# A change to a kernel

A Trainium2 kernel in raw Bass for eight cores. Each change is traced through the code before it is run; then its result is given, and at the end why.

## The inputs

The reference program's inputs, by name, type and shape, before any split over the cores:

~~~text
x: float32 [2, 2048, 512]
ctx_1024: float32 [2, 77, 512]
mask_SxS_ik1: int32 [2048, 2048]
mask_BxS2_ik0: int32 [2, 77]
L0_xattn_q_w: float32 [512, 512]
L0_xattn_q_b: float32 [512]
L0_xattn_k_w: float32 [512, 512]
L0_xattn_k_b: float32 [512]
L0_xattn_v_w: float32 [512, 512]
L0_xattn_v_b: float32 [512]
L0_xattn_o_w: float32 [512, 512]
L0_xattn_o_b: float32 [512]
L0_xattn_cq_w: float32 [512, 512]
L0_xattn_cq_b: float32 [512]
L0_xattn_ck_w: float32 [512, 512]
L0_xattn_ck_b: float32 [512]
L0_xattn_cv_w: float32 [512, 512]
L0_xattn_cv_b: float32 [512]
L0_xattn_co_w: float32 [512, 512]
L0_xattn_co_b: float32 [512]
L0_xattn_lin1_w: float32 [512, 2048]
L0_xattn_lin1_b: float32 [2048]
L0_xattn_lin2_w: float32 [2048, 512]
L0_xattn_lin2_b: float32 [512]
L0_xattn_ln1_g: float32 [512]
L0_xattn_ln1_b: float32 [512]
L0_xattn_ln2_g: float32 [512]
L0_xattn_ln2_b: float32 [512]
L0_xattn_ln3_g: float32 [512]
L0_xattn_ln3_b: float32 [512]
L1_xattn_Wq: float32 [512, 1024]
L1_xattn_bq: float32 [1024]
L1_xattn_Wk: float32 [512, 1024]
L1_xattn_bk: float32 [1024]
L1_xattn_Wv: float32 [512, 1024]
L1_xattn_bv: float32 [1024]
L1_xattn_Wo: float32 [1024, 512]
L1_xattn_bo: float32 [512]
L1_xattn_gamma: float32 [512]
L1_xattn_beta: float32 [512]
~~~

## The kernel

This version passes the check below. Parts that the changes do not touch are left out, as marked.

~~~python
from contextlib import ExitStack
import concourse.bass as bass
from concourse import mybir
F32 = mybir.dt.float32
F32R = mybir.dt.float32r
BF16 = mybir.dt.bfloat16
I32 = mybir.dt.int32
ALU = mybir.AluOpType
ACT = mybir.ActivationFunctionType
AX = mybir.AxisListType
CORES = 8
P = 128
B, S, D = 2, 2048, 512
SHARE = B * S // CORES
PER_BATCH = S // SHARE
T = SHARE // P
KC = D // P
KEYS = 512
NB = S // KEYS
KT = KEYS // P
WT = 3
WIN = WT * P
OPEN = S - WIN
H0, HD0 = 16, 32
H1, HD1 = 16, 64
CTX = 77
FF = 2048
NF = FF // P
EPS = 1e-5
BIG = 2.0 ** 126
BANK = 512
UNIT = KC * BANK
KB = 1024
REGION_KB = 152
JH = P // HD0
# ... lines 36 to 41 stand in the diff
LAGS = 4, 9, 11, 12, 13, 15, 16
class Banks:
    def __init__(self, psum, ready, read):
        self.psum, self.ready, self.read = psum, ready, read
        self.at, self.fills, self.turn, self.last = {}, [0] * 8, 0, [None] * 8
    def plan(self, names, banks=None, wide=False):
        for i, name in enumerate(names):
            assert name not in self.at
            if banks is None:
                bank, self.turn = self.turn, (self.turn + 1) % 8
            else:
                bank = banks[i]
            taken = (bank, bank + 1) if wide else (bank,)
            earlier = sorted({self.last[b] for b in taken if self.last[b]})
            self.fills[bank] += 1
            self.at[name] = len(self.at), bank, self.fills[bank], earlier
            for b in taken:
                self.last[b] = bank, self.fills[bank]
    def read_twice(self, name):
        bank = self.at[name][1]
        self.fills[bank] += 1
        self.last[bank] = bank, self.fills[bank]
    def pair(self, name):
        bank = self.at[name][1]
        return self.psum[:, bank:bank + 2, :]
    def bank(self, name):
        return self.psum[:, self.at[name][1], :]
    def read_of(self, name):
        return self.read[self.at[name][1]]
    def claim(self, pe, name):
        for bank, fills in self.at[name][3]:
            pe.wait_ge(self.read[bank], fills)
        return self.bank(name)
    def made(self, name):
        return self.at[name][0] + 1
    def drained(self, name):
        return self.at[name][2]
def product(pe, out, w, x, first, last):
    pe.matmul(out, w[1], x[0], start=first, stop=False)
    pe.matmul(out, w[0], x[1], start=False, stop=False)
    return pe.matmul(out, w[0], x[0], start=False, stop=last)
class Ring:
    def __init__(self, raw, halves, loaded, hi_done, split):
        self.raw, self.halves, self.loaded, self.hi_done, self.split = raw, halves, loaded, hi_done, split
        self.units, self.index, self.pieces, self.whole = [], {}, {}, [0, 0]
        self.n_split = 0
    def add(self, name, src, is_split, done, pieces=None):
        u = self.index[name] = len(self.units)
        if pieces:
            self.pieces[name] = pieces
        else:
            self.whole[u % 2] += 1
        self.units.append((src, self.n_split if is_split else None, done, self.whole[u % 2]))
        self.n_split += is_split
    def arrived(self, eng, name, c):
        u = self.index[name]
        if name in self.pieces:
            if c % 2 == 0:
                eng.wait_ge(self.pieces[name][c // 2], 16)
        elif c == 0:
            eng.wait_ge(self.loaded[u % 2], 16 * self.units[u][3])
    def load_piece(self, sp, name, c):
        u = self.index[name]
        sp.dma_start(self.raw[u % 2][:, c:c + 2, :].rearrange("p c n -> p (c n)"),
                     self.units[u][0][:, c * BANK:(c + 2) * BANK]).then_inc(self.pieces[name][c // 2], 16)
    def split_value(self, s, c):
        return 4 * (s // 2) + c + 1
    def load(self, sp, name):
        u = self.index[name]
        if u >= 2:
            _, s, done, _ = self.units[u - 2]
            if s is None:
                sp.wait_ge(*done)
            else:
                sp.wait_ge(self.split[s % 2], self.split_value(s, 3))
        sp.dma_start(self.raw[u % 2][:, :, :].rearrange("p c n -> p (c n)"), self.units[u][0]).then_inc(
            self.loaded[u % 2], 16)
    def round(self, eng, name, parts=range(KC), copy=False):
        u = self.index[name]
        s = self.units[u][1]
# ... lines 122 to 150 left out
class Core:
    def __init__(self, nc, ctx, a, out):
        self.nc, self.a, self.out, self.ctx = nc, a, out, ctx
        self.base = -(-nc.sbuf_base // 32) * 32
        self.top = self.base
        psum = ctx.enter_context(nc.psum_tensor("psum", [P, 8, BANK], F32))
        self.banks = Banks(psum, self.sem("bank_ready"), [self.sem(f"bank{b}_read") for b in range(8)])
    def sem(self, name):
        return self.ctx.enter_context(self.nc.semaphore(name))
# ... lines 160 to 165 left out
        return t
    def at(self, name, kb, shape, dt=F32):
        return self.nc.alloc_sbuf_tensor_at(name, shape, dt, offset=self.region + int(kb * KB))
    def halves_at(self, name, kb, shape):
        size = 4
        for n in shape[1:]:
            size *= n
        return [self.at(f"{name}_hi", kb, shape, F32R), self.at(f"{name}_lo", kb + size / KB, shape, F32R)]
def attention_order():
    for t in range(WT):
        for c in range(KC):
            yield "value", (t, c)
            if t == WT - 1 and c > 0:
                yield "near", c - 1
    for o in range(KC):
        yield "key", o
        yield "near", 3 + o
    for c in range(KC):
        yield "context_value", c
        if c == 2:
            yield "rows", 0
        yield "near", 7 + c
    for n in range(11, EARLY):
        yield "near", n
    for s in range(SLOTS):
        yield "score", s
        j, r = divmod(s, WT * KC)
        pair = EARLY + s // 3 * 2 + s % 3
        if s % 3 < 2 and pair < PAIRS:
            yield "near", pair
        if r == 3 and j < JH - 1:
            yield "rows", j + 1
        if j > 0:
            if r == 3:
                yield "weigh", (j - 1, 2)
                yield "sum", (j - 1, 0)
                yield "sum", (j - 1, 1)
            if r == 7:
                yield "turn", j - 1
            if r == 10:
                yield "spread", j - 1
        if r == 11:
            yield "weigh", (j, 0)
            yield "weigh", (j, 1)
        if s == SLOTS - 4:
            yield "verdict", 0
    yield "sum", (JH - 1, 0)
    yield "sum", (JH - 1, 1)
    yield "sum", (JH - 1, 2)
    yield "weigh", (JH - 1, 2)
    yield "turn", JH - 1
    yield "spread", JH - 1
def cross_order(blocks, amid, ahead=0):
    pieces = 2 * blocks
    turn, weigh, product, total, norm, flip, flipped = LAGS
    late = ((("flipped", 0), flipped + pieces), *((("weigh", b), weigh + 2 * b) for b in range(blocks)),
            *((("out", p), product + p) for p in range(pieces)), (("sum", 0), total + pieces),
            (("norm", 0), norm + pieces), (("flip", 0), flip + pieces))
    for i in range(-ahead, 4 * T + flipped - 3 + pieces):
        if i + ahead < 4 * T:
            yield "score", i + ahead
        if 0 <= i - turn < 4 * T:
            yield "turn", i - turn
        yield from amid.get(i, ())
        for (what, part), lag in late:
            if i >= lag and (i - lag) % 4 == 0 and (i - lag) // 4 < T:
                yield what, ((i - lag) // 4, part)
class Setup:
    def __init__(self, k):
        self.k = k
        self.ident, self.ones = k.keep("ident", [P, P]), k.keep("ones", [P, HD0])
        self.half = k.keep("minus_half", [P, 1])
        self.columns = k.keep("bias_columns", [P, COLUMNS])
        self.context = k.keep("context_t", [P, KC, CTX])
        self.made = k.sem("constants_made")
        self.columns_in, self.context_in = k.sem("columns_in"), k.sem("context_in")
    def gpsimd(self, pool):
        pool.memset(self.ident[:, :], 0.0).then_inc(self.made, 1)
        pool.memset(self.half[:, :], -0.5).then_inc(self.made, 1)
        pool.memset(self.ones[:, :], 1.0).then_inc(self.made, 1)
# ... lines 246 to 252 stand in the diff
            self.context_in, 16)
COLUMN, COLUMNS = {}, 0
for _name, _n in (("q", 4), ("k", 4), ("cq", 4), ("ck", 4), ("lin1", 16), ("q1", 8), ("k1", 8)):
    COLUMN[_name] = COLUMNS
    COLUMNS += _n
class Choice:
    def __init__(self, k, setup):
        self.k, self.setup = k, setup
        self.mask = [k.at(f"mask{b}", kb, [P, T, KEYS], I32) for b, kb in enumerate((120, 132, 140, 132))]
        self.first = k.at("first_row", 128, [P, WIN], I32)
        self.differs = k.at("mask_differs", 120, [P, T, WIN])
        self.row, self.bias = k.at("window_row", 78, [1, WIN], I32), k.at("window_bias", 80, [1, WIN])
        self.least, self.bad = k.keep("least_mask", [P, NB + 2]), k.keep("bad", [P, 2])
        self.other = k.keep("other_mask", [1, 1], I32)
        self.mask_in = [k.sem(f"mask{b}_in") for b in range(NB)]
        self.row_in, self.first_in = k.sem("window_row_in"), k.sem("first_row_in")
        self.bias_made = k.sem("window_bias_made")
        self.seen, self.step = k.sem("mask_seen"), k.sem("choice_step")
    def sync_row(self, sp):
        sp.dma_start(self.row[:, :], self.k.a["mask_first"].unsqueeze(0)).then_inc(self.row_in, 16)
    def sync_first(self, sp):
        sp.dma_start(self.first[:, :], self.k.a["mask_first"].partition_broadcast(P)).then_inc(self.first_in, 16)
    def sync_mask(self, sp, b):
        sp.dma_start(self.mask[b][:, :, :].rearrange("p t n -> p (t n)"),
                     self.k.a["mask_blocks"][b * P:(b + 1) * P, :]).then_inc(self.mask_in[b], 16)
    def vector_bias(self, dve):
        dve.wait_ge(self.row_in, 16)
        dve.tensor_scalar(self.bias[:, :], self.row[:, :], 0.0, -BIG, ALU.not_equal, ALU.mult).then_inc(
            self.bias_made, 1)
    def vector_look(self, dve, b):
        dve.wait_ge(self.mask_in[b], 16)
        part = self.mask[b][:, :, :] if b < NB - 1 else self.mask[b][:, :, 0:KEYS - WIN]
        dve.tensor_reduce(self.least[:, b:b + 1], part, AX.XY, ALU.min, apply_absolute_value=True).then_inc(
            self.seen, 1)
    def vector_window(self, dve):
        dve.wait_ge(self.first_in, 16)
        dve.tensor_reduce(self.least[:, NB + 1:NB + 2], self.first[:, :], AX.X, ALU.min,
                          apply_absolute_value=True).then_inc(self.seen, 1)
        dve.wait_ge(self.seen, 1)
        dve.tensor_tensor(self.differs[:, :, :], self.mask[NB - 1][:, :, KEYS - WIN:KEYS],
                          self.first[:, :].unsqueeze(1).to_broadcast([P, T, WIN]), ALU.not_equal).then_inc(self.seen, 1)
        dve.wait_ge(self.seen, NB + 2)
        dve.tensor_reduce(self.least[:, NB:NB + 1], self.differs[:, :, :], AX.XY, ALU.max).then_inc(self.seen, 1)
    def vector_decide(self, dve):
        dve.wait_ge(self.seen, NB + 3)
        dve.tensor_reduce(self.bad[:, 0:1], self.least[:, 0:NB], AX.X, ALU.min).then_inc(self.step, 1)
        dve.wait_ge(self.step, 1)
        dve.scalar_tensor_tensor(self.bad[:, 1:2], self.bad[:, 0:1], 0.0, self.least[:, NB:NB + 1], ALU.is_equal,
                                 ALU.add).then_inc(self.step, 1)
        dve.wait_ge(self.step, 2)
        dve.scalar_tensor_tensor(self.bad[:, 0:1], self.least[:, NB + 1:NB + 2], 0.0, self.bad[:, 1:2],
                                 ALU.not_equal, ALU.add).then_inc(self.step, 1)
    def tensor(self, pe):
        banks = self.k.banks
        out = banks.claim(pe, "verdict")
        pe.wait_ge(self.setup.made, Setup.MADE)
        pe.wait_ge(self.step, 3)
        pe.matmul(out[0:HD0, 0:2], self.setup.ones[:, :], self.bad[:, :], start=True, stop=True).then_inc(
            banks.ready, 1)
    def vector_other(self, dve):
        banks = self.k.banks
        dve.wait_ge(banks.ready, banks.made("verdict"))
        dve.tensor_scalar(self.other[:, :], banks.bank("verdict")[0:1, 0:1], 0.0, None, ALU.is_gt).then_inc(
            banks.read_of("verdict"), 1)
        dve.wait_ge(banks.read_of("verdict"), banks.drained("verdict"))
class Projections:
    def __init__(self, k, setup, choice):
        self.k, self.setup, self.choice = k, setup, choice
        self.x_raw = k.at("own_x_t", 84, [P, KC, SHARE])
        self.x = k.halves_at("own_xt", 92, [P, KC, SHARE])
        self.wx_raw = k.at("window_x", 120, [P, KC, WIN])
        self.wx = k.halves_at("window_xt", 108, [P, KC, WIN])
        self.nat = {"q": k.halves_at("query_chunks", 0, [P, KC, SHARE]), "k": k.halves_at("key_chunks", 120, [P, KC, WIN])}
        self.q = k.at("q_stack", 16, [P, JH, KC, SHARE], F32R)
        self.keys = k.at("k_stack", 48, [P, JH, KC, WIN], F32R)
        self.v = k.at("v", 72, [P, WT, D])
        self.v_row = k.at("v_bias_row", 148, [P, D])
        self.x_in = [k.sem(f"own_x{c}_in") for c in range(2)]
        self.wx_in = k.sem("window_x_in")
        self.x_hi, self.x_split = k.sem("own_x_hi"), k.sem("own_x_split")
# ... lines 333 to 335 left out
        self.rows_one = k.sem("stack_rows_one")
# ... lines 337 to 347 left out
        banks = self.k.banks
# ... lines 349 to 449 left out
        self.k, self.setup, self.name, self.hd = k, setup, name, hd
# ... lines 451 to 502 left out
        banks = self.k.banks
# ... lines 504 to 512 left out
        banks = self.k.banks
# ... lines 514 to 519 left out
class Attention:
    SCALE = float(HD0) ** -0.5
    def __init__(self, k, setup, proj, choice, context):
        self.k, self.setup, self.proj, self.choice, self.context = k, setup, proj, choice, context
        self.weights = [k.at(f"weights{c}", 84 + 8 * c, [P, KC, SHARE]) for c in range(WT)]
        self.both = k.at("weights_added", 108, [P, KC, SHARE])
# ... lines 526 to 531 left out
        self.one = k.keep("inverse_sums", [P, T, KC])
# ... lines 533 to 538 left out
        banks = k.banks
# ... lines 540 to 564 left out
    def tensor(self, pe):
        banks, proj, ident = self.k.banks, self.proj, self.setup.ident
        for what, n in attention_order():
# ... lines 568 to 585 left out
            elif what == "rows":
                out = banks.claim(pe, f"m{n}")
                pe.wait_ge(self.setup.made, Setup.MADE)
# ... lines 589 to 591 left out
                pe.transpose(out[0:KC * T, 0:P], self.most[n][:, :], ident[:, :]).then_inc(banks.ready, 1)
# ... lines 593 to 629 left out
            elif what == "turn":
                out = banks.claim(pe, f"t{n}")
                pe.wait_ge(banks.read_of(f"sum{n}"), banks.drained(f"sum{n}"))
                for qt in range(T):
                    last = pe.transpose(out[:, qt * P:(qt + 1) * P], self.sums[:, qt * P:(qt + 1) * P], ident[:, :])
                last.then_inc(banks.ready, 1)
            elif what == "spread":
                out = banks.claim(pe, f"i{n}")
                pe.wait_ge(self.repeated, n + 1)
                for qt in range(T):
                    last = pe.transpose(out[:, qt * P:(qt + 1) * P], self.spread[:, qt * P:(qt + 1) * P], ident[:, :])
# ... lines 641 to 644 left out
        banks = self.k.banks
# ... lines 646 to 659 left out
        banks = self.k.banks
# ... lines 661 to 666 left out
        banks = self.k.banks
# ... lines 668 to 676 left out
        banks = self.k.banks
# ... lines 678 to 682 left out
        banks = self.k.banks
# ... lines 684 to 686 left out
        banks = self.k.banks
# ... lines 688 to 699 left out
        banks = self.k.banks
# ... lines 701 to 705 left out
        banks = self.k.banks
# ... lines 707 to 712 left out
        banks = self.k.banks
# ... lines 714 to 720 left out
        banks = self.k.banks
# ... lines 722 to 745 left out
        banks = self.k.banks
# ... lines 747 to 751 left out
class AllKeys:
    SCALE = Attention.SCALE
    def __init__(self, k, setup, proj):
        self.k, self.setup, self.out = k, setup, proj.nat["q"]
# ... lines 756 to 763 left out
        self.banks = Banks(k.banks.psum, k.sem("all_ready"), [k.sem(f"all_bank{b}_read") for b in range(8)])
# ... lines 765 to 774 left out
        banks, a = self.banks, self.k.a
# ... lines 776 to 789 left out
    def tensor(self, pe):
        banks, ident = self.banks, self.setup.ident
# ... lines 792 to 804 left out
        for n, (qt, o, j) in enumerate(self.units):
# ... lines 806 to 810 left out
            for b in range(NB):
                out = banks.claim(pe, f"t{n}_{b}")
                pe.wait_ge(self.normed, n + 1)
                for c in range(KT):
                    first = b * KEYS + c * P
                    last = pe.transpose(out[:, c * P:(c + 1) * P], self.weights[:, first:first + P], ident[:, :])
# ... lines 817 to 826 left out
        banks = self.banks
# ... lines 828 to 836 left out
        banks = self.banks
# ... lines 838 to 880 left out
class Tail:
    def __init__(self, k, setup, name, stream, rows, xt):
        self.k, self.setup, self.name, self.x, self.rows, self.xt = k, setup, name, stream, rows, xt
# ... lines 884 to 902 left out
    def pool_bias(self, pool, t, before=None):
# ... lines 904 to 911 left out
        banks, x = self.k.banks, self.x[:, t, :]
# ... lines 913 to 935 left out
    def turn(self, pe, t):
        banks = self.k.banks
        out = banks.claim(pe, self.xn(t))
        pe.wait_ge(self.normed, t + 1)
        for c in range(KC):
            last = pe.transpose(out[:, c * P:(c + 1) * P], self.x[:, t, c * P:(c + 1) * P], self.setup.ident[:, :])
        last.then_inc(banks.ready, 1)
    def scalar_turned(self, act, t):
        banks = self.k.banks
# ... lines 945 to 948 left out
        banks = self.k.banks
# ... lines 950 to 961 left out
        banks = self.k.banks
# ... lines 963 to 983 left out
class Cross:
    def __init__(self, k, setup, name, heads, hd, context, before, tail, q_units, o_units, q_kb, at, kd_kb, sc_kb,
                 pt_kb, small_kb, mask_kb=None, amid=None, filler=None):
        self.k, self.setup, self.name, self.hd, self.context = k, setup, name, hd, context
        self.before, self.tail, self.q_units, self.o_units, self.masked = before, tail, q_units, o_units, mask_kb is not None
# ... lines 989 to 1010 left out
        banks = self.k.banks
# ... lines 1012 to 1043 left out
        banks = self.k.banks
# ... lines 1045 to 1081 left out
    def tensor(self, pe):
        k, banks, name = self.k, self.k.banks, self.name
# ... lines 1084 to 1087 left out
        for what, n in self.order():
# ... lines 1089 to 1103 left out
            elif what == "turn":
# ... lines 1105 to 1107 left out
                for h in range(4):
                    last = pe.transpose(out[0:CTX, h * P:(h + 1) * P], self.sc[t % 2][:, g * 4 + h, :],
                                        self.setup.ident[:, :])
# ... lines 1111 to 1150 left out
        banks, name = self.k.banks, f"{self.name}_q{o}_{half}"
# ... lines 1152 to 1157 left out
        banks, name = self.k.banks, f"{self.name}_q{o}_{half}"
# ... lines 1159 to 1165 left out
        banks, name = self.k.banks, self.name
# ... lines 1167 to 1196 left out
        banks, name = self.k.banks, self.name
# ... lines 1198 to 1239 left out
    def gpsimd(self, pool, between):
        heads = 4
        def norm(n):
            t, g = divmod(n, 4)
            pool.wait_ge(self.inverted, n + 1)
            part = self.sc[t % 2][:, g * heads:(g + 1) * heads, :]
            pool.tensor_tensor(part, part, self.inverse[:, 4 * n:4 * n + 4].unsqueeze(2).to_broadcast([P, heads, CTX]),
                               ALU.mult).then_inc(self.weighted, 1)
        for what, n in self.order():
            if what == "score":
                if n >= 1:
                    norm(n - 1)
                if n == 4 * T - 1:
                    norm(n)
            elif what == "norm":
                self.tail.pool_rstd(pool, n[0])
            between(what, n)
# ... lines 1257 to 1259 left out
        self.k, self.setup, self.before, self.tail = k, setup, before, tail
# ... lines 1261 to 1305 left out
        banks = self.k.banks
# ... lines 1307 to 1314 left out
    def gpsimd(self, pool, between):
        banks = self.k.banks
        for o in range(NF):
            between(o)
            pool.wait_ge(self.hi_done, o + 1)
            pool.wait_ge(banks.read_of(f"h{o}"), banks.drained(f"h{o}"))
            pool.tensor_tensor(self.h[1][:, o, :], self.raw[:, o % self.RING, :], self.h[0][:, o, :].bitcast(F32),
                               ALU.subtract).then_inc(self.split, 1)
def build(nc, a, out):
    with ExitStack() as ctx:
# ... lines 1325 to 1333 left out
        setup = Setup(k)
# ... lines 1335 to 1340 left out
                     {"v1_0": 116, "v1_1": 124})
        banks = k.banks
        choice = Choice(k, setup)
        proj = Projections(k, setup, choice)
        att = Attention(k, setup, proj, choice, c0)
        everywhere = AllKeys(k, setup, proj)
        tail1 = Tail(k, setup, "ln1", k.stream, rows0, xt)
        join = Join(k, att, tail1)
        tail2 = Tail(k, setup, "ln2", k.stream, rows1, xt)
        cross = Cross(k, setup, "cross", H0, HD0, c0, tail1, tail2, ["cq"], ["co"], 62, att.out, 78, 88, 98, 114,
                      amid={1: (("key", 0),), 2: (("keyed", 0), ("key", 1)), 3: (("keyed", 1),),
                            **{4 + o: (("query", o),) for o in range(4)}}, filler=c1)
        cross.plan()
        tail3 = Tail(k, setup, "ln3", k.stream, rows0, xt)
        feed = Feed(k, setup, tail2, tail3)
        tail4 = Tail(k, setup, "ln4", k.stream, rows1, None)
        second = Cross(k, setup, "second", H1, HD1, c1, tail3, tail4, ["q1_0", "q1_1"], ["o1_0", "o1_1"], 62,
                       k.halves_at("second_att", 94, [P, 8, SHARE]), 132, 142, 0, 126, 43,
                       amid={o: (("query", o),) for o in range(8)})
        second.plan()
        assert k.top <= k.region, (k.top, k.region)
        def until(name):
            return ready, banks.made(name)
        last_tile = T - 1
        for name, split, done in (
                ("q", 1, until("q3")), ("k", 1, until("k3")), ("v", 1, until(f"v{WT - 1}")), ("o", 1, until(tail1.y(last_tile))), ("cq", 1, until("cross_q3_1")),
                ("k1_0", 0, until("c1_k0")), ("k1_1", 0, until("c1_k1")), ("co", 1, until(tail2.y(last_tile))),
                ("lin1_0", 1, until("h3")),
                *((f"lin1_{f}", 1, until(f"h{4 * f + 3}")) for f in range(1, 4)),
                *((f"lin2_{f}", 1, (feed.used, f + 1) if f < 3 else until(tail3.y(last_tile))) for f in range(4)),
                ("q1_0", 1, until("second_q3_1")), ("q1_1", 1, until("second_q7_1")),
                ("o1_0", 1, until(tail4.y(last_tile))), ("o1_1", 1, until(tail4.y(last_tile)))):
            pieces = [k.sem(f"{name}_piece{c}_in") for c in range(2)] if name in ("q", "k") else None
            k.ring.add(name, a["weights"][WEIGHT[name]], split, done, pieces)
        ring = k.ring
        stream_in = k.sem("stream_in")
        stored = k.sem("stored")
        with nc.Block() as block:
            @block.sync
            def _(sp):
                for c in (0, 2):
                    proj.sync_x(sp, c)
                    ring.load_piece(sp, "q", c)
                proj.sync_wx(sp)
                for c in (0, 2):
                    ring.load_piece(sp, "k", c)
                setup.sync(sp)
                choice.sync_row(sp)
                proj.sync_v_row(sp)
                ring.load(sp, "v")
                c0.sync(sp, "ck")
                proj.evicted(sp, "q")
                for j in range(2):
                    proj.sync_q(sp, j)
                proj.evicted(sp, "k")
                for j in range(2):
                    proj.sync_k(sp, j)
                    proj.sync_bias(sp, j)
                c0.sync(sp, "cv")
                sp.dma_start(c0.row[:, :], a["cv_b"].partition_broadcast(CTX)).then_inc(c0.row_in, 16)
                for j in range(2, JH):
                    proj.sync_q(sp, j)
                    proj.sync_k(sp, j)
                    proj.sync_bias(sp, j)
                ring.load(sp, "o")
                ring.load(sp, "cq")
                for j in range(JH):
                    sp.wait_ge(proj.stacks_in[j], proj.STACKED)
                sp.wait_ge(ready, banks.made("s0"))
                choice.sync_mask(sp, 0)
                choice.sync_first(sp)
                choice.sync_mask(sp, 1)
                choice.sync_mask(sp, 2)
                sp.wait_ge(ready, banks.made(f"s{WT * KC - 1}"))
                sp.dma_start(k.stream[:, :, :], a["x"].rearrange("(t p) n -> p t n", p=P)).then_inc(stream_in, 16)
                sp.wait_ge(ready, banks.made(f"s{2 * WT * KC - 1}"))
                tail1.sync_rows(sp)
                sp.wait_ge(choice.seen, 2)
                choice.sync_mask(sp, 3)
                ring.load(sp, "k1_0")
# ... lines 1421 to 1426 stand in the diff
            @block.scalar
            def _(act):
                for c in range(KC):
                    proj.scalar_x(act, c)
                    ring.round(act, "q", (c,))
                proj.scalar_wx(act)
                ring.round(act, "k")
                proj.scalar_q(act)
                ring.round(act, "v")
                proj.scalar_k(act)
                att.scalar_rows(act, 0)
                att.scalar_send(act, 0)
                for s in range(SLOTS):
                    j, r = divmod(s, WT * KC)
                    att.exp(act, s)
                    if j == 0 and r % 3 == 1:
                        ring.round(act, "o", (r // 3,))
                    if j == 1 and r % 3 == 1:
                        ring.round(act, "cq", (r // 3,))
                    if r == 4 and j < JH - 1:
                        att.scalar_rows(act, j + 1)
                    if r == 6 and j < JH - 1:
                        att.scalar_send(act, j + 1)
                    if j > 0 and r == 5:
                        att.scalar_sums(act, j - 1)
                        att.scalar_av(act, j - 1)
                    if j > 1 and r == 1:
                        att.scalar_hi(act, j - 2)
                att.scalar_hi(act, JH - 2)
                att.scalar_sums(act, JH - 1)
                att.scalar_av(act, JH - 1)
                att.scalar_hi(act, JH - 1)
            @block.vector
            def _(dve):
                for c in range(KC):
                    proj.vector_x(dve, c)
                    ring.rest(dve, "q", (c,))
                proj.vector_wx(dve)
                ring.rest(dve, "k")
                choice.vector_bias(dve)
                proj.vector_q(dve)
                ring.rest(dve, "v")
                proj.vector_k(dve)
                proj.vector_v(dve, 0)
                proj.vector_v(dve, 1)
                for n in range(EARLY):
                    att.vector_near(dve, n)
                    if n == 1:
                        proj.vector_v(dve, 2)
                    if n == 6:
                        c0.vector_k(dve)
                    if n == 8:
                        att.vector_rows(dve, 0)
                    if n == 10:
                        c0.vector_v(dve)
                for s in range(SLOTS):
                    j, r = divmod(s, WT * KC)
                    pair = EARLY + s // 3 * 2 + s % 3
                    if s % 3 < 2 and pair < PAIRS:
                        att.vector_near(dve, pair)
                    if r == 3 and j < JH - 1:
                        att.vector_rows(dve, j + 1)
                    if j > 0:
                        if r == 8:
                            att.vector_invert(dve, j - 1)
                        if r == 11:
                            att.vector_divide(dve, j - 1)
                    if s in (28, 29, 30, 38):
                        choice.vector_look(dve, (28, 29, 30, 38).index(s))
                    if s == 39:
                        choice.vector_window(dve)
                    if s == 40:
                        choice.vector_decide(dve)
                choice.vector_other(dve)
                att.vector_invert(dve, JH - 1)
                att.vector_divide(dve, JH - 1)
# ... lines 1503 to 1511 stand in the diff
                    if j == 0:
                        ring.rest(pool, "o")
                    else:
                        att.lo(pool, j - 1)
                        ring.rest(pool, "cq", range(2 * j - 2, 2 * j))
                pool.wait_ge(stream_in, 16)
                for t in range(T):
                    tail1.pool_bias(pool, t)
                att.lo(pool, JH - 2)
        other = nc.values_load(choice.other[:, :], min_val=0, max_val=1)
        with nc.If(other):
            with nc.Block() as block:
                @block.sync
                def _(sp):
                    everywhere.sync(sp)
                @block.tensor
                def _(pe):
                    everywhere.tensor(pe)
                @block.scalar
                def _(act):
                    everywhere.scalar(act)
                @block.vector
                def _(dve):
                    everywhere.vector(dve)
        with nc.Else():
            with nc.Block() as block:
                @block.gpsimd
                def _(pool):
                    pool.wait_ge(att.split, JH + 1)
        with nc.Block() as block:
            @block.sync
            def _(sp):
                tail2.sync_rows(sp)
                for name in ("co", "lin1_0", "lin1_1"):
                    ring.load(sp, name)
                    if name == "co":
                        c1.sync(sp, "v1_0")
                        c1.sync(sp, "v1_1")
                sp.wait_ge(tail1.normed, T)
                tail3.sync_rows(sp)
                sp.wait_ge(ready, banks.made(tail2.y(T - 1)))
                sp.dma_start(c1.row[:, :], a["v1_b"].partition_broadcast(CTX)).then_inc(c1.row_in, 16)
                sp.dma_start(second.mask_i[:, :], a["context_mask"]).then_inc(second.mask_in, 16)
                for f in range(2, 4):
                    ring.load(sp, f"lin1_{f}")
                sp.wait_ge(tail2.normed, T)
                tail4.sync_rows(sp)
                for f in range(4):
                    ring.load(sp, f"lin2_{f}")
                for name in ("q1_0", "q1_1", "o1_0", "o1_1"):
                    ring.load(sp, name)
                for t in range(T):
                    sp.wait_ge(tail4.normed, t + 1)
                    sp.dma_start(out[t * P:(t + 1) * P, :], k.stream[:, t, :]).then_inc(stored, 16)
                sp.wait_ge(stored, 16 * T)
            @block.tensor
            def _(pe):
                join.tensor(pe)
                cross.tensor_q(pe)
                cross.tensor(pe)
                feed.tensor_up(pe)
                feed.tensor_down(pe)
                second.tensor_q(pe)
                second.tensor(pe)
            @block.scalar
            def _(act):
                cross.scalar_kd(act)
                for t in range(T):
                    tail1.scalar_turned(act, t)
                for o in range(cross.ng):
                    cross.scalar_q(act, o, 0)
                cross.scalar(act)
                tail2.scalar_turned(act, T - 1)
                ring.round(act, "lin1_1")
                for f in range(4):
                    feed.scalar(act, f)
                    if f == 2:
                        second.scalar_kd(act)
                    ring.round(act, f"lin1_{f + 2}" if f < 2 else f"lin2_{f - 2}")
                ring.round(act, "lin2_2")
# ... lines 1592 to 1690 left out
    shared.update(v_b=first["v_b"], cv_b=first["cv_b"], v1_b=second["bv"])
# ... lines 1692 to 1700 left out
    for core in range(CORES):
# ... lines 1702 to 1720 left out
~~~

## The check

Each version is built for the chip and then run in the instruction-level simulator with its race detector on. The run must end, and the outputs must be finite and agree with the reference within bounds. A version can fail by a data race, a semaphore race, a deadlock, NaN or inf, wrong values, a read of memory that it has not written, or a refusal by the build. The simulator fills memory that was never written with NaN and refuses most reads of bytes that still belong to an earlier tile.

## Change 1, to the kernel above

~~~diff
--- before.py
+++ after.py
@@ -36,6 +36,7 @@
 SLOTS = JH * WT * KC
 PAIRS = JH * KC * T // 2
 EARLY = 14
+WARM = 12
 ROWS, BIASED_ROWS = 99, 97
 VECTOR_AHEAD, SCALAR_AHEAD = 1, 0
 LAST_MOVES = 8
@@ -246,7 +247,12 @@
         pool.wait_ge(self.made, 1)
         pool.affine_select(out=self.ident[:, :], in_=self.ident[:, :], compare_op=ALU.not_equal, fill=1.0,
                            base=0, pattern=[[-1, P]], channel_multiplier=1).then_inc(self.made, 1)
+        pool.wait_ge(self.made, self.MADE)
     MADE = 4
+    def tensor_warm(self, pe):
+        pe.wait_ge(self.made, self.MADE)
+        for n in range(WARM):
+            pe.matmul(self.k.banks.psum[:, 7, 0:P], self.ident[:, :], self.ident[:, :], start=True, stop=True)
     def sync(self, sp):
         sp.dma_start(self.columns[:, :], self.k.a["columns"]).then_inc(self.columns_in, 16)
         sp.dma_start(self.context[:, :, :].rearrange("p c n -> p (c n)"), self.k.a["context_t"]).then_inc(
@@ -1421,6 +1427,7 @@
                 ring.load(sp, "k1_1")
             @block.tensor
             def _(pe):
+                setup.tensor_warm(pe)
                 proj.tensor_q(pe)
                 proj.tensor_k(pe)
                 att.tensor(pe)
@@ -1503,9 +1510,9 @@
                 att.lo_last(dve)
             @block.gpsimd
             def _(pool):
+                setup.gpsimd(pool)
                 for j in range(JH):
                     proj.gpsimd_rows(pool, j)
-                setup.gpsimd(pool)
                 for j in range(JH - 1):
                     for o in range(KC):
                         att.gpsimd_add(pool, j, o)
~~~

### Trace

1. Hunks in order.
   - `WARM = 12`: a new module constant.
   - `Setup.gpsimd` ends with `pool.wait_ge(self.made, self.MADE)`. A new `tensor_warm` waits for `made` at 4, then issues 12 matmuls of `ident` by `ident` into `psum[:, 7, 0:P]`, with no increments.
   - The tensor block calls `setup.tensor_warm(pe)` before `proj.tensor_q(pe)`.
   - The gpsimd block runs `setup.gpsimd(pool)` before the four `proj.gpsimd_rows(pool, j)` calls instead of after them.

2. Names. `MADE = 4` is a class attribute placed after `gpsimd`, but `self.MADE` is looked up at the call, when the class is complete. `WARM` is a module global. `self.k.banks` is set in `Core.__init__`, and `Setup(k)` receives that core. All of them resolve.

3. Count on `made`. The memset of `ident` gives 1, of `half` 2, of `ones` 3, and `affine_select` gives 4. No other printed line increments it. Can the new Pool wait hang? All four increments belong to Pool instructions issued before it, and the only wait between them is `wait_ge(self.made, 1)`, which the first memset satisfies. The total is exactly 4, so the new wait ends.

4. Can the wait at 1 be met by the wrong memset before `ident` is filled? The Trainium skill's GPSIMD page says the Q7 cores are not held together between Pool instructions, and that an instruction completes when all eight are done. Each core serves its 16 partitions in queue order, so a later memset cannot complete before the `ident` memset has. The move alters neither these instructions nor their order, so the value 1 still implies that `ident` is zeroed.

5. Does the PE read finished bytes? `pe.wait_ge(self.made, self.MADE)` needs 4, and the fourth increment is on `affine_select`, the last writer of `ident`. `ident` is [128,128] from `k.keep`, apart from the region buffers, and no printed line writes it afterwards. The later transposes only read it. Trips n=0, 6 and 11 read the same settled bytes.

6. Operand legality. Stationary and moving operands are F32 in SBUF, 128 partitions by 128 columns. The output is 128 fp32 columns, 512 bytes inside the 2048-byte bank 7, and PSUM is F32. Every trip has `start=True, stop=True`, so it overwrites. The values are an identity, hence finite.

7. Do the 12 overwrites collide with one another or with the first real fill of bank 7? `claim` for a first fill has an empty `earlier` list and waits for nothing, so only PE order separates the warm writes from it. The PSUM page says matmuls start and complete in program order and their writes land in issue order. `claim` hands its banks to the PE for filling, and the printed groups open with `start=True` or use transposes. No stale bit or sum from the warm-up survives such a fill.

8. Could another engine touch bank 7 during the warm-up? A reader waits for `banks.ready` at `made(name)`, an increment attached to a PE instruction issued after all 12 matmuls. As matmuls complete in order, the warm writes are finished by then. The warm matmuls add nothing to `ready`, `fills` or the plan, so `made` and `drained` keep their values. A wide fill that includes bank 7 follows the same argument. No bank conflict is reachable on the printed paths.

9. Row tiles: both operands start at partition 0 and span 128 rows, so the warm-up is one full tile. Successive writes to the same bank are not from different row tiles.

10. The Pool move. The body of `gpsimd_rows` is left out. Does placing it later close a cycle? The setup in front of it waits only for its own increments (step 3) and depends on no PE, SP or ACT instruction. The PE now waits for Pool before `tensor_q`, but Pool reaches 4 before it starts `gpsimd_rows`. Whatever those rows wait for can therefore still arrive. Stack consumers have their own `stack_rows_one` semaphore, whose increment count is untouched.

11. Did the old position protect anything? Setup writes `ident`, `half` and `ones`, each with its own kept storage, so running it first overwrites none of the row buffers. Printed users such as `rows` and the verdict wait for `made` at 4, and the printed transposes without this wait come later on the PE. Pool operations after setup now have a stronger wait in front of them, and no wait was removed.

12. Weighing. The riskiest new access is the unsignalled warm write to bank 7, followed by that bank's first real group and its reader. It closes through PE completion order and the `banks.ready` increment on the later PE instruction. The read of `ident` closes on `made >= 4`. What remains is the unseen body of `gpsimd_rows`. The forecast is that the version runs to the end with unchanged results.

Verdict before the run: it passes the check (chance of passing: 92 in 100).

### Result

The version passed the check. It also gave the right result on a Trainium2 chip.

## Why change 1 passed

A near version failed with a data race:

~~~text
RaceCondition: Serialization hazard (Pool instruction with Q7 core 6 writing SBUF partitions 96-111 then Pool instruction with Q7 core 0 writing SBUF partitions 96-111): the earlier instruction is Pool instruction #9 and engine Pool is only synchronized with Pool instructions through #5 when the current instruction issues; two Q7 cores both reading, or both writing, the same 16 SBUF partitions at the same time can corrupt data and hang the Pool engine (seen on trn2 hardware). Make the Pool engine wait for the earlier instruction's completion before it issues the current one.
Earlier instruction:
[cut]
~~~

From that version to this one:

~~~diff
--- before.py
+++ after.py
@@ -248,4 +248,5 @@
         pool.affine_select(out=self.ident[:, :], in_=self.ident[:, :], compare_op=ALU.not_equal, fill=1.0,
                            base=0, pattern=[[-1, P]], channel_multiplier=1).then_inc(self.made, 1)
+        pool.wait_ge(self.made, self.MADE)
     MADE = 4
     def tensor_warm(self, pe):
~~~

Moving `setup.gpsimd(pool)` ahead of the rows makes the last setup instruction, the `affine_select` on `ident`, a direct neighbour of `proj.gpsimd_rows(pool, 0)`. This was the easiest place to break. By the settled fact on core numbering, in a Pool compute instruction the Q7 cores are counted from the start partition of the operand. `ident` starts at partition 0, so core 6 has 96-111. An operand that starts at partition 96 gives those partitions to core 0. Both may then be writing the same 16 partitions at once.

The message of the near version names exactly that shape: core 6 writing 96-111, then core 0 writing 96-111, with Pool synchronized with itself only through #5 while the earlier instruction is #9. The versions differ only in `pool.wait_ge(self.made, self.MADE)`. That line waits for all four increments, so every setup write has completed before the first row instruction issues. Likely the pair is one of the setup writes and the first compute instruction of `gpsimd_rows`, which probably starts at partition 96; its body is left out, though `ROWS, BIASED_ROWS = 99, 97` fits. In the old order the setup came after the rows; what separated the two there is not printed.

The PE side holds separately: the warm matmuls wait for `made` at 4, and PE writes land in issue order.

The trace in hindsight. The forecast was right, but the trace closed the risk of the move by the wrong reasons. Steps 10 and 11 tested it for a cycle and for shared storage; the real hazard is two Q7 cores on one group of partitions, whatever the buffers. Step 11 noticed "a stronger wait in front of them" without saying what it prevents, and step 3 asked only whether it hangs. Step 12 is false where it says "The riskiest new access is the unsignalled warm write to bank 7": the riskiest is Pool's passage from setup to rows. Its counts, 4 on `made` and 12 matmuls, are right. Step 10 rested on the left-out body of `gpsimd_rows`. The result settles the doubt about that body for the simulator, and the chip run gave the right result.

To carry over. When Pool instructions are moved next to others whose operands start at a different partition, check that Pool waits for the earlier ones to complete, even where the buffers are disjoint, because the Q7 cores are counted from each operand's start partition.
